# A change to a kernel

A Trainium2 kernel in Tile. Each change is traced through the code before it is run; then its result is given, and at the end why.

## The inputs

The reference program's inputs, by name, type and shape:

~~~text
L0_attn_x: float32 [4, 1024, 256]
L0_attn_w_attn: float32 [768, 256]
L0_attn_w_proj: float32 [256, 256]
L0_ffn_gate_w: float32 [8, 256]
L0_ffn_gate_b: float32 [8]
L0_ffn_expert_bias: float32 [8]
L0_ffn_w1: float32 [8, 256, 1024]
L0_ffn_b1: float32 [8, 1024]
L0_ffn_w2: float32 [8, 1024, 256]
L0_ffn_b2: float32 [8, 256]
~~~

## The kernel

This version passes the check below.

~~~python
from contextlib import ExitStack
import concourse.bass as bass
import concourse.tile as tile
from concourse import mybir
from concourse.masks import make_identity
from concourse._compat import with_exitstack
F32 = mybir.dt.float32
F16 = mybir.dt.float16
I32 = mybir.dt.int32
AF = mybir.ActivationFunctionType
ALU = mybir.AluOpType
AX = mybir.AxisListType
ET = mybir.EngineType
PSUM = bass.MemoryType.PSUM
DRAM = bass.MemoryType.DRAM
CAP = 6
SX = 2.0 ** 11
SNUM = 2.0 ** -25
ONE = 2.0 ** 10
EPS_LN = 1e-5
EPS_DEN = 1e-6
FLT_EXP = 0x7F800000
PRODUCTS = ((0, 0), (0, 1), (1, 0))
@with_exitstack
def kernel_body(
    ctx: ExitStack,
    tc: tile.TileContext,
    x: bass.AP,
    w_attn: bass.AP,
    w_proj: bass.AP,
    gate_w: bass.AP,
    gate_b: bass.AP,
    expert_bias: bass.AP,
    w1: bass.AP,
    b1: bass.AP,
    w2: bass.AP,
    b2: bass.AP,
    out: bass.AP,
):
    nc = tc.nc
    B, T, D = x.shape
    E, _, FF = w1.shape
    P = 128
    N = B * T
    NT = N // P
    TB = T // P
    KD = D // P
    KF = FF // P
    NP = D // 32
    BLK = 2 * P
    NJ = E * CAP
    xf = x.rearrange("b t d -> (b t) d")
    of = out.rearrange("b t d -> (b t) d")
    cp = ctx.enter_context(tc.tile_pool(name="const", bufs=1))
    dp = ctx.enter_context(tc.tile_pool(name="dram", bufs=1, space=DRAM))
    pstack = ctx.enter_context(ExitStack())
    ps = pstack.enter_context(tc.tile_pool(name="ps", bufs=1, space=PSUM))
    def psum(tag, name, dt=F32):
        return ps.tile([P, 512 if dt == F32 else 1024], dt, tag=tag, name=name, bufs={"B": 2}.get(tag, 1))
    idf = cp.tile([P, P], F32, name="idf")
    make_identity(nc, idf)
    idh = cp.tile([P, P], F16, name="idh")
    nc.vector.tensor_copy(idh, idf)
    ones = cp.tile([P, P], F32, name="ones")
    nc.vector.memset(ones, 1.0)
    onesh = cp.tile([P, P], F16, name="onesh")
    nc.vector.memset(onesh, 1.0)
    trih = cp.tile([P, P], F16, name="trih")
    nc.gpsimd.affine_select(trih, onesh, [[1, P]], ALU.is_gt, 0.0, base=0, channel_multiplier=-1)
    cmask = cp.tile([P, NP, 64], F32, name="cmask")
    nc.vector.memset(cmask, SNUM)
    for h in range(2):
        nc.gpsimd.affine_select(
            cmask[64 * h : 64 * h + 64], cmask[64 * h : 64 * h + 64],
            [[0, NP], [1, 64]], ALU.is_ge, 0.0, base=0, channel_multiplier=-1,
        )
    smask = cp.tile([P, 2, NP, 17], F32, name="smask")
    nc.vector.memset(smask, SNUM)
    nc.gpsimd.affine_select(
        smask, smask, [[0, 2], [-16, NP], [0, 17]], ALU.is_ge, 0.0, base=0, channel_multiplier=1
    )
    nc.gpsimd.affine_select(
        smask, smask, [[0, 2], [16, NP], [0, 17]], ALU.is_ge, 0.0, base=15, channel_multiplier=-1
    )
    mhalf = cp.tile([P, 8], F32, name="mhalf")
    nc.vector.memset(mhalf, -0.5)
    def pow2_rsqrt(dst, src, n, pool, nm):
        r = pool.tile([P, n], F32, name=f"p2r_{nm}")
        nc.gpsimd.tensor_tensor(r, src, mhalf[:, 0:n], ALU.pow)
        nc.vector.tensor_scalar(dst.bitcast(I32), r.bitcast(I32), FLT_EXP, None, ALU.bitwise_and)
    wqk = [cp.tile([P, KD, 3, 2, P], F16, name=f"wqkv{h}") for h in range(2)]
    wpj = [cp.tile([P, 2, D], F16, name=f"wpj{h}") for h in range(2)]
    wga = [cp.tile([P, KD, E], F16, name=f"wga{h}") for h in range(2)]
    scl = cp.tile([P, 8], F32, name="scl")
    cqk = cp.tile([P, 2], F32, name="cqk")
    sqk = cp.tile([P, 2], F32, name="sqk")
    cpj = cp.tile([P, 1], F32, name="cpj")
    cga = cp.tile([P, 1], F32, name="cga")
    epsd = cp.tile([P, 1], F32, name="epsd")
    gbt = cp.tile([P, E], F32, name="gbt")
    with tc.tile_pool(name="winit", bufs=1) as wi:
        wr = wi.tile([P, 6, D], F32, name="wr")
        nc.scalar.dma_start(wr, w_attn.rearrange("(c p) i -> p c i", p=P))
        wpr = wi.tile([P, 2, D], F32, name="wpr")
        nc.scalar.dma_start(wpr, w_proj.rearrange("(c p) i -> p c i", p=P))
        wgr = wi.tile([E, D], F32, name="wgr")
        nc.scalar.dma_start(wgr, gate_w)
        gb1 = wi.tile([P, E], F32, name="gb1")
        nc.scalar.dma_start(gb1, gate_b.rearrange("(o e) -> o e", o=1).to_broadcast((P, E)))
        nc.scalar.dma_start(gbt, expert_bias.rearrange("(o e) -> o e", o=1).to_broadcast((P, E)))
        nc.vector.tensor_tensor(gbt, gbt, gb1, ALU.add)
        rn = wi.tile([P, 9], F32, name="rn")
        nc.vector.memset(rn, 0.0)
        junk = wi.tile([P, D], F32, name="junk")
        for c in range(6):
            nc.scalar.activation(junk, wr[:, c, :], AF.Square, accum_out=rn[:, c : c + 1])
        for c in range(2):
            nc.scalar.activation(junk, wpr[:, c, :], AF.Square, accum_out=rn[:, 6 + c : 7 + c])
        nc.scalar.activation(junk[:E], wgr, AF.Square, accum_out=rn[:E, 8:9])
        rm = wi.tile([P, 5], F32, name="rm")
        nc.vector.tensor_reduce(rm[:, 0:4], rn[:, 0:8].rearrange("p (a b) -> p a b", b=2), AX.X, ALU.max)
        nc.vector.tensor_copy(rm[:, 4:5], rn[:, 8:9])
        ra = wi.tile([P, 8], F32, name="ra")
        nc.gpsimd.partition_all_reduce(ra[:, 0:5], rm, P, bass.bass_isa.ReduceOp.max)
        nc.vector.tensor_scalar(ra[:, 0:5], ra[:, 0:5], 1e-30, None, ALU.add)
        nc.vector.tensor_scalar(ra[:, 5:7], ra[:, 0:2], 512.0, 2.0, ALU.mult, ALU.add)
        nc.vector.memset(ra[:, 7:8], 1.0)
        pw = wi.tile([P, 8], F32, name="pw")
        pow2_rsqrt(pw, ra, 8, wi, "att")
        nc.vector.tensor_scalar(scl[:, 0:5], pw[:, 0:5], 2.0 ** 15, None, ALU.mult)
        ci = wi.tile([P, 5], F32, name="ci")
        nc.vector.reciprocal(ci, scl[:, 0:5])
        nc.vector.tensor_scalar(cqk, ci[:, 0:2], 1.0 / SX, None, ALU.mult)
        nc.vector.tensor_scalar(cga, ci[:, 4:5], 1.0 / SX, None, ALU.mult)
        nc.vector.tensor_scalar(sqk, pw[:, 5:7], 2.0 ** 15, None, ALU.mult)
        nc.vector.scalar_tensor_tensor(cpj, ci[:, 2:3], 16.0, ci[:, 3:4], ALU.mult, ALU.mult)
        nc.vector.scalar_tensor_tensor(epsd, sqk[:, 0:1], EPS_DEN * SNUM * ONE, sqk[:, 1:2], ALU.mult, ALU.mult)
        def split(pt, shp, hi, lo, col):
            nc.scalar.activation(hi, shp(pt), AF.Copy, scale=scl[:, col : col + 1])
            t = wi.tile([P, D], F32, name="wsp", bufs=2)
            nc.vector.tensor_scalar(t, pt, scl[:, col : col + 1], None, ALU.mult)
            nc.vector.tensor_tensor(lo, shp(t), hi, ALU.subtract)
        for k in range(KD):
            for t3 in range(3):
                pt = psum("VKTY"[(3 * k + t3) % 4], "ptw")[:, :D]
                for c in range(2):
                    nc.tensor.transpose(pt[:, c * P : (c + 1) * P], wr[:, 2 * t3 + c, k * P : (k + 1) * P], idf)
                split(
                    pt,
                    lambda a: a.rearrange("i (p o d) -> i o p d", o=2, d=16),
                    wqk[0][:, k, t3].rearrange("i o (p d) -> i o p d", d=16),
                    wqk[1][:, k, t3].rearrange("i o (p d) -> i o p d", d=16),
                    t3,
                )
        wpp = wi.tile([P, 2, 2, P], F32, name="wpp")
        for o in range(2):
            nc.vector.tensor_copy(
                wpp[:, :, o, :].rearrange("r c (p d) -> r c p d", d=16),
                wpr.rearrange("r c (p o d) -> r c p o d", o=2, d=16)[:, :, :, o, :],
            )
        for o in range(2):
            pt = psum("VK"[o], "ptp")[:, :D]
            for c in range(2):
                nc.tensor.transpose(pt[:, c * P : (c + 1) * P], wpp[:, c, o, :], idf)
            split(pt, lambda a: a, wpj[0][:, o, :], wpj[1][:, o, :], 3)
        pt = psum("V", "ptg")[:, : KD * E]
        for k in range(KD):
            nc.tensor.transpose(pt[:, k * E : (k + 1) * E], wgr[:, k * P : (k + 1) * P], idf[:E, :E])
        split2 = wi.tile([P, KD * E], F32, name="wsg")
        nc.vector.tensor_scalar(split2, pt, scl[:, 4:5], None, ALU.mult)
        nc.vector.tensor_copy(wga[0].rearrange("p k e -> p (k e)"), split2)
        nc.vector.tensor_tensor(
            wga[1].rearrange("p k e -> p (k e)"), split2, wga[0].rearrange("p k e -> p (k e)"), ALU.subtract
        )
    xres = cp.tile([P, NT, D], F32, name="xres")
    NR = 16
    xT = cp.tile([P, 2 * KD, NR * P], F16, name="xT")
    def ring(t, n=1):
        return slice((t % NR) * P, (t % NR) * P + n * P)
    xn_d = dp.tile([N, 2 * D], F16, name="xn_d")
    lgs = cp.tile([P, NT, E], F32, name="lgs")
    ec = ctx.enter_context(tc.tile_pool(name="ec", bufs=1))
    wps = [ctx.enter_context(tc.tile_pool(name="ewa", bufs=1))]
    sp = ctx.enter_context(tc.tile_pool(name="est", bufs=3))
    lctx = ctx.enter_context(ExitStack())
    lp = lctx.enter_context(tc.tile_pool(name="ln", bufs=3))
    XL = 4
    def load_x(g):
        nc.sync.dma_start(
            xres[:, g * XL : (g + 1) * XL, :], xf[g * XL * P : (g + 1) * XL * P, :].rearrange("(t p) d -> p t d", p=P)
        )
    def ln_stats(t0, n):
        st = lp.tile([P, n, 6], F32, name="st")
        mv = lp.tile([P, n, 2], F32, name="mv")
        for j in range(n):
            nc.vector.bn_stats(st[:, j, :], xres[:, t0 + j, :])
            nc.vector.bn_aggr(mv[:, j, :], st[:, j, :])
        ve = lp.tile([P, n], F32, name="ve")
        nc.vector.tensor_scalar(ve, mv[:, :, 1], EPS_LN, None, ALU.add)
        r0 = lp.tile([P, n], F32, name="r0")
        nc.gpsimd.tensor_tensor(r0, ve, mhalf[:, :n], ALU.pow)
        q0 = lp.tile([P, n], F32, name="q0")
        nc.vector.tensor_tensor(q0, r0, r0, ALU.mult)
        nc.vector.tensor_tensor(q0, q0, ve, ALU.mult)
        nc.vector.tensor_scalar(q0, q0, -0.5 * SX, 1.5 * SX, ALU.mult, ALU.add)
        rs = lp.tile([P, n], F32, name="rs")
        nc.vector.tensor_tensor(rs, r0, q0, ALU.mult)
        return mv, rs
    def ln_tile(t, mu, rs):
        xs = lp.tile([P, D], F32, name="xs")
        nc.vector.tensor_scalar(xs, xres[:, t, :], mu, rs, ALU.subtract, ALU.mult)
        xh = lp.tile([P, 2, D], F16, name="xh")
        nc.gpsimd.tensor_scalar(xh[:, 0, :], xs, 1.0, 0.0, ALU.mult, ALU.add)
        nc.vector.tensor_tensor(xh[:, 1, :], xs, xh[:, 0, :], ALU.subtract)
        nc.sync.dma_start(xn_d[t * P : (t + 1) * P, :], xh.rearrange("p h d -> p (h d)"))
        pt = psum("K", f"ptx{t}", F16)[:, : 4 * P].rearrange("p (c t) -> p c t", c=4)
        for c in range(4):
            nc.tensor.transpose(pt[:, c, :], xh[:, c // 2, (c % 2) * P : (c % 2 + 1) * P], idh)
        nc.scalar.copy(xT[:, :, ring(t)], pt)
    def gate_tile(t):
        lg = psum("T", f"lg{t}")[:, :E]
        i = 0
        for hx, hw in PRODUCTS:
            for k in range(KD):
                nc.tensor.matmul(
                    lg, xT[:, 2 * hx + k, ring(t)], wga[hw][:, k, :], start=(i == 0), stop=(i == 5)
                )
                i += 1
        nc.vector.scalar_tensor_tensor(lgs[:, t, :], lg, cga, gbt, ALU.mult, ALU.add)
    def ln_gen():
        for g in range(NT // 4):
            mv, rs = ln_stats(4 * g, 4)
            for j in range(4):
                ln_tile(4 * g + j, mv[:, j, 0:1], rs[:, j : j + 1])
                if 4 * g + j >= 1:
                    gate_tile(4 * g + j - 1)
                yield
        gate_tile(NT - 1)
        yield
    gidx = cp.tile([P, NJ], I32, name="gidx")
    sidx = cp.tile([P, NJ], I32, name="sidx")
    cnt = cp.tile([P, E], I32, name="cnt")
    def route_gen(rp):
        iot = rp.tile([P, P], F32, name="iot")
        nc.gpsimd.iota(iot, [[1, P]], base=0, channel_multiplier=0, allow_small_or_imprecise_dtypes=True)
        pid1 = rp.tile([P, 1], F32, name="pid1")
        nc.gpsimd.iota(pid1, [[0, 1]], base=1, channel_multiplier=1, allow_small_or_imprecise_dtypes=True)
        tid = rp.tile([P, NT], F32, name="tid")
        nc.gpsimd.iota(tid, [[1, NT]], base=0, channel_multiplier=0, allow_small_or_imprecise_dtypes=True)
        rev = rp.tile([P, NT, E], F32, name="rev")
        nc.gpsimd.iota(rev, [[0, NT], [-1, E]], base=E, channel_multiplier=0, allow_small_or_imprecise_dtypes=True)
        yield
        mx = rp.tile([P, NT], F32, name="mx")
        nc.vector.tensor_reduce(mx, lgs, AX.X, ALU.max)
        eq = rp.tile([P, NT, E], F32, name="eq")
        nc.vector.tensor_tensor(eq, lgs, mx.unsqueeze(2).to_broadcast((P, NT, E)), ALU.is_equal)
        yield
        nc.vector.tensor_tensor(eq, eq, rev, ALU.mult)
        fm = rp.tile([P, NT], F32, name="fm")
        nc.vector.tensor_reduce(fm, eq, AX.X, ALU.max)
        oh = rp.tile([P, NT, E], F16, name="oh")
        nc.vector.tensor_tensor(oh, rev, fm.unsqueeze(2).to_broadcast((P, NT, E)), ALU.is_equal)
        yield
        ohf = oh.rearrange("p t e -> p (t e)")
        prk = psum("T", "prk")[:, : NT * E]
        nc.tensor.matmul(prk, trih, ohf, start=True, stop=True)
        rk = rp.tile([P, NT, E], F32, name="rk")
        nc.vector.tensor_copy(rk, prk.rearrange("p (t e) -> p t e", e=E))
        pct = psum("T", "pct")[:, : NT * E]
        nc.tensor.matmul(pct, onesh, ohf, start=True, stop=True)
        ca = rp.tile([P, NT, E], F32, name="ca")
        nc.vector.tensor_copy(ca, pct.rearrange("p (t e) -> p t e", e=E))
        yield
        src = ca
        step = 1
        while step < NT:
            dst = rp.tile([P, NT, E], F32, name="scan", bufs=2)
            nc.vector.tensor_copy(dst[:, :step, :], src[:, :step, :])
            nc.vector.tensor_tensor(dst[:, step:, :], src[:, step:, :], src[:, : NT - step, :], ALU.add)
            src = dst
            step *= 2
            yield
        nc.vector.tensor_copy(cnt, src[:, NT - 1, :])
        nc.vector.tensor_tensor(rk, rk, src, ALU.add)
        nc.vector.tensor_tensor(rk, rk, ca, ALU.subtract)
        yield
        nc.vector.tensor_tensor(rk, rk, oh, ALU.mult)
        rank = rp.tile([P, NT], F32, name="rank")
        nc.vector.tensor_reduce(rank, rk, AX.X, ALU.add)
        yield
        ri = rp.tile([P, NT], I32, name="ri")
        nc.vector.tensor_copy(ri, rank)
        rq = rp.tile([P, NT], I32, name="rq")
        nc.vector.tensor_scalar(rq, ri, 7, None, ALU.logical_shift_right)
        qf = rp.tile([P, NT], F32, name="qf")
        nc.vector.tensor_copy(qf, rq)
        rl = rp.tile([P, NT], F32, name="rl")
        nc.vector.scalar_tensor_tensor(rl, qf, -128.0, rank, ALU.mult, ALU.add)
        yield
        jt = rp.tile([P, NT], F32, name="jt")
        nc.vector.tensor_scalar(jt, fm, -float(CAP), float(E * CAP), ALU.mult, ALU.add)
        nc.vector.tensor_tensor(jt, jt, qf, ALU.add)
        big = rp.tile([P, NT], F32, name="big")
        nc.vector.tensor_scalar(big, qf, CAP - 0.5, 4096.0, ALU.is_gt, ALU.mult)
        nc.vector.tensor_tensor(jt, jt, big, ALU.add)
        yield
        pf = rp.tile([P, 2 * NJ], F32, name="pf")
        CH = 8
        for c in range(0, NT, CH):
            cc = slice(c, c + CH)
            bt = rp.tile([P, CH, 2, NJ], F16, name="bt", bufs=2)
            at = rp.tile([P, CH, P], F16, name="at", bufs=2)
            nc.vector.tensor_tensor(
                at, iot.unsqueeze(1).to_broadcast((P, CH, P)), rl[:, cc].unsqueeze(2).to_broadcast((P, CH, P)),
                ALU.is_equal,
            )
            yield
            nc.vector.tensor_tensor(
                bt[:, :, 1, :], iot[:, :NJ].unsqueeze(1).to_broadcast((P, CH, NJ)),
                jt[:, cc].unsqueeze(2).to_broadcast((P, CH, NJ)), ALU.is_equal,
            )
            nc.vector.tensor_scalar(bt[:, :, 0, :], bt[:, :, 1, :], pid1, None, ALU.mult)
            nc.vector.tensor_tensor(
                bt[:, :, 1, :], bt[:, :, 1, :], tid[:, cc].unsqueeze(2).to_broadcast((P, CH, NJ)), ALU.mult
            )
            yield
            pp = psum("T", "pp")[:, : 2 * NJ]
            for t in range(CH):
                nc.tensor.matmul(
                    pp, at[:, t, :], bt[:, t, :, :].rearrange("p a j -> p (a j)"), start=(t == 0), stop=(t == CH - 1)
                )
            if c == 0:
                nc.vector.tensor_copy(pf, pp)
            else:
                nc.vector.tensor_tensor(pf, pf, pp, ALU.add)
            yield
        tk = rp.tile([P, NJ], F32, name="tk")
        nc.vector.scalar_tensor_tensor(tk, pf[:, NJ:], 128.0, pf[:, :NJ], ALU.mult, ALU.add)
        g0 = rp.tile([P, NJ], F32, name="g0")
        nc.vector.tensor_scalar(g0, tk, -1.0, 0.0, ALU.add, ALU.max)
        nc.vector.tensor_copy(gidx, g0)
        nc.vector.tensor_scalar(g0, tk, 0.5, 2.0 * N, ALU.is_lt, ALU.mult)
        nc.vector.tensor_tensor(g0, g0, tk, ALU.add)
        nc.vector.tensor_scalar(g0, g0, -1.0, None, ALU.add)
        nc.vector.tensor_copy(sidx, g0)
        yield
    b1t = ec.tile([P, E, KF], F32, name="b1t")
    nsq = ec.tile([P, E, 8], F32, name="nsq")
    ecs = ec.tile([P, E, 8], F32, name="ecs")
    bst = ec.tile([P, E, KF], F32, name="bst")
    WC = KD * FF
    WQ = WC // 2
    experts = {}
    def bias_gen():
        b1r = ec.tile([KF * E, P], F32, name="b1r")
        nc.scalar.dma_start(b1r, b1.rearrange("e (c f) -> (e c) f", f=P))
        nc.gpsimd.memset(nsq, 0.0)
        yield
        pb = psum("T", "pb")[:, : E * KF]
        nc.tensor.transpose(pb, b1r, idf[: KF * E, : KF * E])
        nc.vector.tensor_copy(b1t.rearrange("p e c -> p (e c)"), pb)
        yield
    def expert_gen(e):
        wp = wps[e % len(wps)]
        wh = wp.tile([P, 2 * WC], F16, name="wh")
        wl = wp.tile([P, 2 * WC], F16, name="wl")
        junk = ec.tile([P, WQ], F16, name="junke")
        sc = ecs[:, e, 0:3]
        s12 = ec.tile([P, 2], F32, name=f"s12_{e}")
        nc.scalar.activation(junk[:, :KF], b1t[:, e, :], AF.Square, scale=0.125, accum_out=nsq[:, e, 4:5])
        for m in range(2):
            quarters = []
            for i in range(2 * m, 2 * m + 2):
                wq = sp.tile([P, WQ], F32, name="wq")
                if m == 0:
                    nc.sync.dma_start(wq, w1[e, i * P : (i + 1) * P, :])
                else:
                    h = (i - 2) * (KF // 2) * P
                    nc.sync.dma_start(
                        wq.rearrange("p (k d) -> p k d", d=D),
                        w2[e, h : h + (KF // 2) * P, :].rearrange("(k p) d -> p k d", p=P),
                    )
                quarters.append(wq)
            yield
            for i in range(2):
                nc.scalar.activation(junk, quarters[i], AF.Square, accum_out=nsq[:, e, 2 * m + i : 2 * m + i + 1])
                yield
            n2 = ec.tile([P, 1], F32, name=f"n2_{e}_{m}")
            nc.vector.tensor_tensor(n2, nsq[:, e, 2 * m : 2 * m + 1], nsq[:, e, 2 * m + 1 : 2 * m + 2], ALU.add)
            if m == 0:
                nc.vector.tensor_tensor(n2, n2, nsq[:, e, 4:5], ALU.add)
            pn = psum("T", f"pn{e}_{m}")[:, 0:1]
            nc.tensor.matmul(pn, ones, n2, start=True, stop=True)
            n3 = ec.tile([P, 1], F32, name=f"n3_{e}_{m}")
            nc.vector.tensor_scalar(n3, pn, 1e-30, None, ALU.add)
            yield
            pow2_rsqrt(s12[:, m : m + 1], n3, 1, ec, f"e{e}_{m}")
            nc.vector.tensor_scalar(sc[:, m : m + 1], s12[:, m : m + 1], 2.0 ** 14, None, ALU.mult)
            if m == 0:
                nc.vector.tensor_scalar(bst[:, e, :], b1t[:, e, :], s12[:, 0:1], 2.0 ** 10, ALU.mult, ALU.mult)
            else:
                nc.vector.scalar_tensor_tensor(sc[:, 2:3], s12[:, 0:1], 2.0 ** 24, s12[:, 1:2], ALU.mult, ALU.mult)
                nc.vector.reciprocal(sc[:, 2:3], sc[:, 2:3])
            yield
            for i in range(2):
                qs_ = slice((2 * m + i) * WQ, (2 * m + i + 1) * WQ)
                col = sc[:, m : m + 1]
                nc.scalar.activation(wh[:, qs_], quarters[i], AF.Copy, scale=col)
                nc.vector.scalar_tensor_tensor(wl[:, qs_], quarters[i], col, wh[:, qs_], ALU.mult, ALU.subtract)
                yield
        experts[e] = dict(
            w1=[w[:, :WC].rearrange("p (k f) -> p k f", k=KD) for w in (wh, wl)],
            w2=[w[:, WC:].rearrange("p (k d) -> p k d", k=KF) for w in (wh, wl)],
            bs=bst[:, e, :], c2=ecs[:, e, 2:3],
        )
    actx = ctx.enter_context(ExitStack())
    fp = actx.enter_context(tc.tile_pool(name="attf", bufs=2))
    hp = actx.enter_context(tc.tile_pool(name="atth", bufs=2))
    yp = actx.enter_context(tc.tile_pool(name="atty", bufs=2))
    one = actx.enter_context(tc.tile_pool(name="atto", bufs=1))
    NST = 2
    qst = [one.tile([112, NP, BLK], F16, name=f"qst{i}") for i in range(NST)]
    kst = [one.tile([112, 2, NP, BLK], F16, name=f"kst{i}") for i in range(NST)]
    NV = 4
    vts = [[one.tile([P, 2, 2 * NP, 17], F16, name=f"v{i}_{h}") for h in range(2)] for i in range(NV)]
    for i in range(NST):
        nc.gpsimd.memset(qst[i], 0.0)
        nc.gpsimd.memset(kst[i], 0.0)
    for i in range(NV):
        for h in range(2):
            nc.gpsimd.memset(vts[i][h], 0.0)
        nc.gpsimd.memset(vts[i][0][0:64, 0, :, 16:17], ONE)
        nc.gpsimd.memset(vts[i][0][64:128, 1, :, 16:17], ONE)
    SW = 2 * NP * 17
    SH = NP * 17
    hls, kts, ahs, snap, pys, yhs, yTs, pSs = {}, {}, {}, {}, {}, {}, {}, {}
    def qk_part(g, t3):
        if t3 == 0:
            hls[g] = hp.tile([P, 2, 2, 2, BLK], F16, name="hl", bufs=4)
        hl = hls[g]
        tok = ring(2 * g, 2)
        pq = psum("A", f"pq{g}_{t3}").rearrange("p (o t) -> p o t", o=2)
        for o in range(2):
            i = 0
            for hw, hx in PRODUCTS:
                for k in range(KD):
                    nc.tensor.matmul(
                        pq[:, o, :], wqk[hw][:, k, t3, o, :], xT[:, 2 * hx + k, tok], start=(i == 0), stop=(i == 5)
                    )
                    i += 1
        ex = fp.tile([P, 2, BLK], F32, name="ex")
        nc.scalar.activation(ex, pq, AF.Exp, scale=cqk[:, t3 : t3 + 1])
        nc.gpsimd.tensor_scalar(ex, ex, 1.0, -1.0, ALU.min, ALU.add)
        nc.vector.scalar_tensor_tensor(ex, pq, cqk[:, t3 : t3 + 1], ex, ALU.mult, ALU.max)
        ff = fp.tile([P, 2, BLK], F32, name="ff")
        nc.scalar.activation(ff, ex, AF.Identity, scale=sqk[:, t3 : t3 + 1], bias=sqk[:, t3 : t3 + 1])
        nc.gpsimd.tensor_scalar(hl[:, 0, :, t3, :], ff, 1.0, 0.0, ALU.mult, ALU.add)
        nc.vector.tensor_tensor(hl[:, 1, :, t3, :], ff, hl[:, 0, :, t3, :], ALU.subtract)
    def stack_part(g):
        hl = hls[g]
        dd = dp.tile([2, 2, 2, P, BLK], F16, name="qk_d", bufs=3)
        nc.sync.dma_start(dd.rearrange("h o s r t -> r (h o s) t"), hl.rearrange("r h o s t -> r (h o s) t"))
        qs, ks = qst[g % NST], kst[g % NST]
        for o in range(2):
            for j in range(3):
                rw = slice(64 * o + 16 * j, 64 * o + 16 * j + 16)
                nc.sync.dma_start(qs[rw], dd[(0, 0, 1)[j], o, 0].rearrange("(p d) t -> d p t", d=16))
                nc.sync.dma_start(ks[rw, o], dd[(0, 1, 0)[j], o, 1].rearrange("(p d) t -> d p t", d=16))
    def v_part(t):
        vt = vts[t % NV]
        pv = psum("V", f"pv{t}")[:, : 2 * P].rearrange("p (c f) -> p c f", c=2)
        for c in range(2):
            r0 = ring(t).start + 64 * c
            cs = slice(r0, r0 + 64)
            for o in range(2):
                i = 0
                for hx, hw in PRODUCTS:
                    for k in range(KD):
                        nc.tensor.matmul(
                            pv[64 * o : 64 * o + 64, c, :], xT[:, 2 * hx + k, cs], wqk[hw][:, k, 2, o, :],
                            start=(i == 0), stop=(i == 5),
                        )
                        i += 1
        for o in range(2):
            rw = slice(64 * o, 64 * o + 64)
            pvo = pv[rw].rearrange("p c (q e) -> p (c q) e", e=16)
            nc.scalar.mul(vt[0][rw, o, :, 0:16], pvo, 2.0 ** -15)
            nc.vector.scalar_tensor_tensor(
                vt[1][rw, o, :, 0:16], pvo, 2.0 ** -15, vt[0][rw, o, :, 0:16], ALU.mult, ALU.subtract
            )
    def ktr_part(t):
        hl, tl = hls[t // 2], t % 2
        pk = psum("K", f"pk{t}", F16)[:, : 4 * P].rearrange("p (h c f) -> p h c f", h=2, c=2)
        for h in range(2):
            for c in range(2):
                for o in range(2):
                    nc.tensor.transpose(
                        pk[64 * o : 64 * o + 64, h, c, :],
                        hl[:, h, o, 1, tl * P + 64 * c : tl * P + 64 * c + 64], idh,
                    )
        kts[t] = yp.tile([P, 2, 2, P], F16, name="kt", bufs=3)
        nc.scalar.copy(kts[t], pk)
    def score_part(t, c):
        g, tl = t // 2, t % 2
        qs, ks = qst[g % NST], kst[g % NST]
        lt = slice(tl * P + 64 * c, tl * P + 64 * c + 64)
        pc = psum("B", f"pc{t}_{c}").rearrange("p (q t) -> p q t", q=NP)
        for q in range(NP):
            for o in range(2):
                nc.tensor.matmul(pc[64 * o : 64 * o + 64, q, :], ks[:, o, q, lt], qs[:, q, lt], start=True, stop=True)
        sc = fp.tile([P, NP, 64], F32, name="sc", bufs=3)
        nc.vector.tensor_tensor(sc, pc, cmask, ALU.mult)
        ah = hp.tile([P, NP, 64], F16, name="ah", bufs=4)
        al = hp.tile([P, NP, 64], F16, name="al", bufs=4)
        nc.scalar.copy(ah, sc)
        nc.gpsimd.tensor_tensor(al, sc, ah, ALU.subtract)
        ahs[t, c] = (ah, al)
    def state_part(t, c):
        ch = 2 * (t % TB) + c
        if ch == 2 * TB - 1:
            return
        if ch == 0:
            pSs[0] = psum("S", f"pS{t}")[:, :SW]
        pS, kt, vt = pSs[0], kts[t], vts[t % NV]
        for i, (hk, hv) in enumerate(PRODUCTS):
            nc.tensor.matmul(
                pS.rearrange("p (o f) -> p o f", o=2), kt[:, hk, c, :],
                vt[hv][:, :, c * NP : (c + 1) * NP, :].rearrange("p o q e -> p o (q e)"),
                start=(ch == 0 and i == 0), stop=(i == 2), skip_group_check=(ch > 0),
            )
        sf = yp.tile([P, SW], F32, name="sf")
        nc.vector.tensor_tensor(sf, pS, smask.rearrange("p o q e -> p (o q e)"), ALU.mult)
        sh = [yp.tile([P, SW], F16, name=f"sh{h}", bufs=4) for h in range(2)]
        nc.scalar.copy(sh[0], sf)
        nc.gpsimd.tensor_tensor(sh[1], sf, sh[0], ALU.subtract)
        snap[t, c] = sh
    def y_part(t, c):
        ch = 2 * (t % TB) + c
        g, tl = t // 2, t % 2
        if c == 0:
            pys[t] = psum("Y", f"py{t}")[:, :SW].rearrange("p (o q e) -> p o q e", o=2, e=17)
        py, hl, vt = pys[t], hls[g], vts[t % NV]
        lt = slice(tl * P + 64 * c, tl * P + 64 * c + 64)
        rw = slice(64 * c, 64 * c + 64)
        first = True
        if ch > 0:
            sh = snap.pop((t, 0) if c == 1 else (t - 1, 1))
            for o in range(2):
                for hq, hs in PRODUCTS:
                    nc.tensor.matmul(
                        py[rw, o].rearrange("p q e -> p (q e)"), hl[:, hq, o, 0, lt],
                        sh[hs][:, o * SH : (o + 1) * SH], start=first, stop=False,
                    )
                    first = False
        aa = ahs.pop((t, c))
        for q in range(NP):
            for i, (ha, hv) in enumerate(PRODUCTS):
                nc.tensor.matmul(
                    py[rw, :, q, :], aa[ha][:, q, :], vt[hv][:, :, c * NP + q, :],
                    start=first, stop=(q == NP - 1 and i == 2),
                )
                first = False
        if c == 0:
            return
        pyf = pys.pop(t).rearrange("p o q e -> p (o q) e")
        dn = yp.tile([P, 2 * NP], F32, name="dn")
        nc.vector.tensor_scalar(dn, pyf[:, :, 16], epsd, 1.0 / ONE, ALU.add, ALU.mult)
        nc.vector.reciprocal(dn, dn)
        yf = yp.tile([P, 2 * NP, 16], F32, name="yf")
        nc.vector.tensor_tensor(yf, pyf[:, :, 0:16], dn.unsqueeze(2).to_broadcast((P, 2 * NP, 16)), ALU.mult)
        yh = yp.tile([P, 2, D], F16, name="yh")
        yff = yf.rearrange("p q e -> p (q e)")
        nc.gpsimd.tensor_scalar(yh[:, 0, :], yff, 1.0, 0.0, ALU.mult, ALU.add)
        nc.vector.tensor_tensor(yh[:, 1, :], yff, yh[:, 0, :], ALU.subtract)
        yhs[t] = yh
    def ytr_part(t):
        yh = yhs.pop(t)
        pt = psum("T", f"pyt{t}", F16)[:, : 4 * P].rearrange("p (c t) -> p c t", c=4)
        for c in range(4):
            nc.tensor.transpose(pt[:, c, :], yh[:, c // 2, (c % 2) * P : (c % 2 + 1) * P], idh)
        yTs[t] = yp.tile([P, 4, P], F16, name="yT")
        nc.scalar.copy(yTs[t], pt)
    def proj_part(t):
        yT = yTs.pop(t)
        po = psum("T", f"po{t}")[:, :D]
        i = 0
        for hy, hw in PRODUCTS:
            for o in range(2):
                nc.tensor.matmul(po, yT[:, 2 * hy + o, :], wpj[hw][:, o, :], start=(i == 0), stop=(i == 5))
                i += 1
        nc.vector.scalar_tensor_tensor(xres[:, t, :], po, cpj, xres[:, t, :], ALU.mult, ALU.add)
    def take(gen, n):
        for _ in range(n):
            if next(gen, "done") == "done":
                return False
        return True
    for g in range(NT // XL):
        load_x(g)
    ln = ln_gen()
    take(ln, 4)
    ln_done = 4
    rctx = ExitStack()
    def later():
        rp = rctx.enter_context(tc.tile_pool(name="rt", bufs=1))
        yield from bias_gen()
        yield from route_gen(rp)
        yield from expert_gen(0)
    bg = later()
    def on(t, f, *a):
        if 0 <= t < NT:
            f(t, *a)
    for n in range(-4, NT + 2):
        on(n + 1, score_part, 0)
        on(n + 1, state_part, 0)
        on(n, y_part, 0)
        if n % 2 == 0 and 0 <= n // 2 + 2 < NT // 2:
            qk_part(n // 2 + 2, 0)
        elif n % 2 == 1 and 0 <= (n + 3) // 2 < NT // 2:
            qk_part((n + 3) // 2, 1)
            stack_part((n + 3) // 2)
        on(n + 1, score_part, 1)
        on(n + 1, state_part, 1)
        on(n, y_part, 1)
        on(n - 1, ytr_part)
        on(n + 2, v_part)
        on(n + 2, ktr_part)
        on(n - 1, proj_part)
        while ln_done < min(NT + 1, n + 14):
            take(ln, 1)
            ln_done += 1
            if ln_done > 2 * (n + 4) + 7:
                break
        if ln_done > NT:
            take(bg, 3)
    for _ in bg:
        pass
    rctx.close()
    actx.close()
    lctx.close()
    pstack.close()
    ps = ctx.enter_context(tc.tile_pool(name="ps2", bufs=1, space=PSUM))
    def psum(tag, name, dt=F32):
        return ps.tile(
            [P, 512 if dt == F32 else 1024], dt, tag=tag, name=name, bufs={"H": 4, "Y": 2}.get(tag, 1)
        )
    yt_d = dp.tile([N, D], F32, name="yt_d")
    ec2 = ctx.enter_context(tc.tile_pool(name="ec2", bufs=1))
    wps.append(ctx.enter_context(tc.tile_pool(name="ewb", bufs=1)))
    tp = ctx.enter_context(tc.tile_pool(name="et", bufs=3))
    b2t = ec2.tile([P, E, D], F32, name="b2t")
    nc.scalar.dma_start(
        b2t.rearrange("p e d -> p (e d)"), b2.rearrange("(o e) d -> o (e d)", o=1).to_broadcast((P, E * D))
    )
    engines = (ET.PE, ET.Activation, ET.DVE)
    NYO = 4
    yos = [ec2.tile([P, D], F32, name=f"yo{i}") for i in range(NYO)]
    for y in yos:
        nc.gpsimd.memset(y, 0.0)
    scatters = []
    def gather_tile(j):
        xg = tp.tile([P, 2 * D], F16, name="xg", bufs=6)
        nc.gpsimd.indirect_dma_start(
            out=xg, out_offset=None, in_=xn_d[:, :],
            in_offset=bass.IndirectOffsetOnAxis(ap=gidx[:, j : j + 1], axis=0),
        )
        return xg
    def transpose_tile(j, xg):
        pt = psum("T", f"pxt{j}", F16)[:, : 4 * P].rearrange("p (c t) -> p c t", c=4)
        for c in range(4):
            nc.tensor.transpose(pt[:, c, :], xg[:, c * P : (c + 1) * P], idh)
        xgt = tp.tile([P, 4, P], F16, name="xgt")
        nc.scalar.copy(xgt, pt)
        return xgt
    def ffn_tile(w, xgt, yo, j):
        hf = tp.tile([P, KF, P], F32, name="hf", bufs=2)
        hs = [tp.tile([P, KF, P], F16, name=f"hs{h}", bufs=2) for h in range(2)]
        for c in range(KF):
            ph = psum("H", f"ph{j}_{c}")[:, :P]
            i = 0
            for hw, hx in PRODUCTS:
                for k in range(KD):
                    nc.tensor.matmul(
                        ph, w["w1"][hw][:, k, c * P : (c + 1) * P], xgt[:, 2 * hx + k, :], start=(i == 0), stop=(i == 5)
                    )
                    i += 1
            nc.scalar.activation(hf[:, c, :], ph, AF.Relu, bias=w["bs"][:, c : c + 1], scale=2.0 ** -15)
            if c % 2 == 1:
                cs = slice(c - 1, c + 1)
                nc.vector.tensor_copy(hs[0][:, cs, :], hf[:, cs, :])
                nc.vector.tensor_tensor(hs[1][:, cs, :], hf[:, cs, :], hs[0][:, cs, :], ALU.subtract)
        py = psum("Y", f"pye{j}")[:, :D]
        i = 0
        for c in range(KF):
            for hh, hw in PRODUCTS:
                nc.tensor.matmul(py, hs[hh][:, c, :], w["w2"][hw][:, c, :], start=(i == 0), stop=(i == 3 * KF - 1))
                i += 1
        nc.vector.scalar_tensor_tensor(yo, py, w["c2"], w["b2"], ALU.mult, ALU.add)
    def scatter_tile(j, yo):
        ins = nc.gpsimd.indirect_dma_start(
            out=yt_d[:, :], out_offset=bass.IndirectOffsetOnAxis(ap=sidx[:, j : j + 1], axis=0), in_=yo,
            in_offset=None, bounds_check=N - 1, oob_is_err=False,
        )
        for s in scatters:
            tc.declare_no_dep(ins.ins, s.ins, reason="the tiles scatter to distinct rows")
        scatters.append(ins)
    GA = 4
    xgs = {j: gather_tile(j) for j in range(GA)}
    xgts = {0: transpose_tile(0, xgs.pop(0))}
    for e in range(E):
        w = dict(experts.pop(e), b2=b2t[:, e, :])
        ne = nc.values_load(cnt[0:1, e : e + 1], engines=engines, min_val=0, max_val=N)
        nxt = expert_gen(e + 1) if e + 1 < E else iter(())
        for i in range(CAP):
            j = e * CAP + i
            if j + GA < NJ:
                xgs[j + GA] = gather_tile(j + GA)
            if j + 1 < NJ:
                xgts[j + 1] = transpose_tile(j + 1, xgs.pop(j + 1))
            yo = yos[j % NYO]
            xgt = xgts.pop(j)
            if i < 2:
                ffn_tile(w, xgt, yo, j)
            else:
                with tc.If(ne > i * P):
                    ffn_tile(w, xgt, yo, j)
            scatter_tile(j, yo)
            take(nxt, 4)
        for _ in nxt:
            pass
    with tc.tile_pool(name="fin", bufs=4) as op:
        for c in range(NT // 2):
            ya = op.tile([P, 2, D], F32, name="ya")
            rows = slice(c * 2 * P, (c + 1) * 2 * P)
            nc.sync.dma_start(ya, yt_d[rows, :].rearrange("(t p) d -> p t d", p=P))
            nc.vector.tensor_tensor(ya, ya, xres[:, 2 * c : 2 * c + 2, :], ALU.add)
            nc.scalar.dma_start(of[rows, :].rearrange("(t p) d -> p t d", p=P), ya)
_INS = [
    "L0_attn_x", "L0_attn_w_attn", "L0_attn_w_proj", "L0_ffn_gate_w", "L0_ffn_gate_b",
    "L0_ffn_expert_bias", "L0_ffn_w1", "L0_ffn_b1", "L0_ffn_w2", "L0_ffn_b2",
]
_OUTS = [((4, 1024, 256), "float32")]
def kernel(**inputs):
    import numpy as _np
    import concourse.bacc as _bacc
    import concourse.tile as _tile
    from concourse import mybir as _mybir
    from concourse.bass_utils import run_bass_kernel_spmd as _run
    nc = _bacc.Bacc("TRN2", target_bir_lowering=False, num_devices=1)
    arrays, args = {}, []
    for name in _INS:
        a = _np.ascontiguousarray(inputs[name])
        arrays[f"in_{name}_dram"] = a
        args.append(nc.dram_tensor(f"in_{name}_dram", a.shape, _mybir.dt.from_np(a.dtype), kind="ExternalInput").ap())
    for i, (shape, dtype) in enumerate(_OUTS):
        dt = _mybir.dt.from_np(_np.dtype(dtype))
        args.append(nc.dram_tensor(f"out_{i}_dram", shape, dt, kind="ExternalOutput").ap())
    with _tile.TileContext(nc) as tc:
        kernel_body(tc, *args)
    r = _run(nc, [arrays], core_ids=[0])
    got = tuple(r.results[0][f"out_{i}_dram"] for i in range(len(_OUTS)))
    return got[0]
~~~

## The check

Each version is built for the chip and then run in the instruction-level simulator with its race detector on. The run must end, and the outputs must be finite and agree with the reference within bounds. A version can fail by a data race, a semaphore race, a deadlock, NaN or inf, wrong values, a read of memory that it has not written, or a refusal by the build. The simulator fills memory that was never written with NaN and refuses most reads of bytes that still belong to an earlier tile. Tile gives a tile its slot at its first write; tiles of one tag take their slots in the order in which the code first writes them, while other ready work may be reordered; a deadlock over slots is found when the kernel is built. The race detector takes semaphore waits and drains, with what follows from them, as order. Queue order serves between TensorE's matmuls and transposes, except in the row-tile case below; on another engine it does not order a compute instruction's write after an earlier compute instruction's read, whatever the distance. It also counts as data races, when nothing orders them, two engines on one PSUM bank and 32-partition quadrant, reads included; two matmuls from different row tiles of one tiling mode into one bank and quadrant; and two Pool instructions in which different Q7 cores both read or both write the same 16 partitions, the cores being counted from each operand's start partition. A wait on an engine's compute instruction covers its earlier compute instructions. Most reads of SBUF or PSUM bytes last written under another tensor's name are refused, padding included.

## Change 1, to the kernel above

~~~diff
--- before.py
+++ after.py
@@ -189,30 +189,42 @@
         nc.sync.dma_start(
             xres[:, g * XL : (g + 1) * XL, :], xf[g * XL * P : (g + 1) * XL * P, :].rearrange("(t p) d -> p t d", p=P)
         )
-    def ln_stats(t0, n):
-        st = lp.tile([P, n, 6], F32, name="st")
-        mv = lp.tile([P, n, 2], F32, name="mv")
-        for j in range(n):
-            nc.vector.bn_stats(st[:, j, :], xres[:, t0 + j, :])
-            nc.vector.bn_aggr(mv[:, j, :], st[:, j, :])
-        ve = lp.tile([P, n], F32, name="ve")
-        nc.vector.tensor_scalar(ve, mv[:, :, 1], EPS_LN, None, ALU.add)
-        r0 = lp.tile([P, n], F32, name="r0")
-        nc.gpsimd.tensor_tensor(r0, ve, mhalf[:, :n], ALU.pow)
-        q0 = lp.tile([P, n], F32, name="q0")
-        nc.vector.tensor_tensor(q0, r0, r0, ALU.mult)
-        nc.vector.tensor_tensor(q0, q0, ve, ALU.mult)
+    lns = {}
+    def ln_stats(t):
+        g, j = t // 4, t % 4
+        if j == 0:
+            lns[g] = dict(
+                st=lp.tile([P, 4, 6], F32, name="st"), mv=lp.tile([P, 4, 2], F32, name="mv", bufs=4),
+                rs=lp.tile([P, 4], F32, name="rs", bufs=4),
+            )
+        d = lns[g]
+        nc.vector.bn_stats(d["st"][:, j, :], xres[:, t, :])
+        nc.vector.bn_aggr(d["mv"][:, j, :], d["st"][:, j, :])
+        if j == 3:
+            d["ve"] = lp.tile([P, 4], F32, name="ve")
+            nc.vector.tensor_scalar(d["ve"], d["mv"][:, :, 1], EPS_LN, None, ALU.add)
+            d["r0"] = lp.tile([P, 4], F32, name="r0")
+            nc.gpsimd.tensor_tensor(d["r0"], d["ve"], mhalf[:, :4], ALU.pow)
+    def ln_rstd(g):
+        d = lns[g]
+        q0 = lp.tile([P, 4], F32, name="q0")
+        nc.vector.tensor_tensor(q0, d["r0"], d["r0"], ALU.mult)
+        nc.vector.tensor_tensor(q0, q0, d["ve"], ALU.mult)
         nc.vector.tensor_scalar(q0, q0, -0.5 * SX, 1.5 * SX, ALU.mult, ALU.add)
-        rs = lp.tile([P, n], F32, name="rs")
-        nc.vector.tensor_tensor(rs, r0, q0, ALU.mult)
-        return mv, rs
-    def ln_tile(t, mu, rs):
+        nc.vector.tensor_tensor(d["rs"], d["r0"], q0, ALU.mult)
+    def ln_norm(t):
+        d, j = lns[t // 4], t % 4
         xs = lp.tile([P, D], F32, name="xs")
-        nc.vector.tensor_scalar(xs, xres[:, t, :], mu, rs, ALU.subtract, ALU.mult)
+        nc.vector.tensor_scalar(xs, xres[:, t, :], d["mv"][:, j, 0:1], d["rs"][:, j : j + 1], ALU.subtract, ALU.mult)
         xh = lp.tile([P, 2, D], F16, name="xh")
         nc.gpsimd.tensor_scalar(xh[:, 0, :], xs, 1.0, 0.0, ALU.mult, ALU.add)
+        lns["xs", t], lns["xh", t] = xs, xh
+    def ln_lo(t):
+        xs, xh = lns.pop(("xs", t)), lns["xh", t]
         nc.vector.tensor_tensor(xh[:, 1, :], xs, xh[:, 0, :], ALU.subtract)
         nc.sync.dma_start(xn_d[t * P : (t + 1) * P, :], xh.rearrange("p h d -> p (h d)"))
+    def ln_tr(t):
+        xh = lns.pop(("xh", t))
         pt = psum("K", f"ptx{t}", F16)[:, : 4 * P].rearrange("p (c t) -> p c t", c=4)
         for c in range(4):
             nc.tensor.transpose(pt[:, c, :], xh[:, c // 2, (c % 2) * P : (c % 2 + 1) * P], idh)
@@ -227,16 +239,6 @@
                 )
                 i += 1
         nc.vector.scalar_tensor_tensor(lgs[:, t, :], lg, cga, gbt, ALU.mult, ALU.add)
-    def ln_gen():
-        for g in range(NT // 4):
-            mv, rs = ln_stats(4 * g, 4)
-            for j in range(4):
-                ln_tile(4 * g + j, mv[:, j, 0:1], rs[:, j : j + 1])
-                if 4 * g + j >= 1:
-                    gate_tile(4 * g + j - 1)
-                yield
-        gate_tile(NT - 1)
-        yield
     gidx = cp.tile([P, NJ], I32, name="gidx")
     sidx = cp.tile([P, NJ], I32, name="sidx")
     cnt = cp.tile([P, E], I32, name="cnt")
@@ -433,11 +435,10 @@
         nc.gpsimd.memset(vts[i][0][64:128, 1, :, 16:17], ONE)
     SW = 2 * NP * 17
     SH = NP * 17
-    hls, kts, ahs, snap, pys, yhs, yTs, pSs = {}, {}, {}, {}, {}, {}, {}, {}
-    def qk_part(g, t3):
+    exs, hls, kts, ahs, snap, pys, yhs, yTs, pSs, scs, sfs, pvs, yfs = {}, {}, {}, {}, {}, {}, {}, {}, {}, {}, {}, {}, {}
+    def qk_pe(g, t3):
         if t3 == 0:
             hls[g] = hp.tile([P, 2, 2, 2, BLK], F16, name="hl", bufs=4)
-        hl = hls[g]
         tok = ring(2 * g, 2)
         pq = psum("A", f"pq{g}_{t3}").rearrange("p (o t) -> p o t", o=2)
         for o in range(2):
@@ -448,25 +449,33 @@
                         pq[:, o, :], wqk[hw][:, k, t3, o, :], xT[:, 2 * hx + k, tok], start=(i == 0), stop=(i == 5)
                     )
                     i += 1
+        col = slice(t3, t3 + 1)
         ex = fp.tile([P, 2, BLK], F32, name="ex")
-        nc.scalar.activation(ex, pq, AF.Exp, scale=cqk[:, t3 : t3 + 1])
-        nc.gpsimd.tensor_scalar(ex, ex, 1.0, -1.0, ALU.min, ALU.add)
-        nc.vector.scalar_tensor_tensor(ex, pq, cqk[:, t3 : t3 + 1], ex, ALU.mult, ALU.max)
-        ff = fp.tile([P, 2, BLK], F32, name="ff")
-        nc.scalar.activation(ff, ex, AF.Identity, scale=sqk[:, t3 : t3 + 1], bias=sqk[:, t3 : t3 + 1])
-        nc.gpsimd.tensor_scalar(hl[:, 0, :, t3, :], ff, 1.0, 0.0, ALU.mult, ALU.add)
-        nc.vector.tensor_tensor(hl[:, 1, :, t3, :], ff, hl[:, 0, :, t3, :], ALU.subtract)
-    def stack_part(g):
+        nc.scalar.activation(ex, pq, AF.Exp, scale=cqk[:, col])
+        x1 = fp.tile([P, 2, BLK], F32, name="x1")
+        nc.scalar.activation(x1, pq, AF.Identity, scale=cqk[:, col], bias=1.0)
+        exs[g, t3] = (ex, x1)
+    def qk_phi(g, t3):
+        ex, x1 = exs[g, t3]
+        nc.vector.scalar_tensor_tensor(ex, ex, 1.0, x1, ALU.min, ALU.max)
+        nc.scalar.activation(hls[g][:, 0, :, t3, :], ex, AF.Copy, scale=sqk[:, t3 : t3 + 1])
+    def qk_lo(g, t3):
+        ex, _ = exs.pop((g, t3))
         hl = hls[g]
-        dd = dp.tile([2, 2, 2, P, BLK], F16, name="qk_d", bufs=3)
-        nc.sync.dma_start(dd.rearrange("h o s r t -> r (h o s) t"), hl.rearrange("r h o s t -> r (h o s) t"))
-        qs, ks = qst[g % NST], kst[g % NST]
+        nc.vector.scalar_tensor_tensor(
+            hl[:, 1, :, t3, :], ex, sqk[:, t3 : t3 + 1], hl[:, 0, :, t3, :], ALU.mult, ALU.subtract
+        )
+        dd = dp.tile([2, 2, P, BLK], F16, name=f"qk_d{t3}", bufs=3)
+        nc.sync.dma_start(dd.rearrange("h o r t -> r h o t"), hl[:, :, :, t3, :])
+        dst = qst[g % NST] if t3 == 0 else kst[g % NST]
         for o in range(2):
             for j in range(3):
                 rw = slice(64 * o + 16 * j, 64 * o + 16 * j + 16)
-                nc.sync.dma_start(qs[rw], dd[(0, 0, 1)[j], o, 0].rearrange("(p d) t -> d p t", d=16))
-                nc.sync.dma_start(ks[rw, o], dd[(0, 1, 0)[j], o, 1].rearrange("(p d) t -> d p t", d=16))
-    def v_part(t):
+                h = ((0, 0, 1), (0, 1, 0))[t3][j]
+                nc.sync.dma_start(
+                    dst[rw] if t3 == 0 else dst[rw, o], dd[h, o].rearrange("(p d) t -> d p t", d=16)
+                )
+    def v_pe(t):
         vt = vts[t % NV]
         pv = psum("V", f"pv{t}")[:, : 2 * P].rearrange("p (c f) -> p c f", c=2)
         for c in range(2):
@@ -481,10 +490,16 @@
                             start=(i == 0), stop=(i == 5),
                         )
                         i += 1
+        pvs[t] = []
         for o in range(2):
             rw = slice(64 * o, 64 * o + 64)
             pvo = pv[rw].rearrange("p c (q e) -> p (c q) e", e=16)
             nc.scalar.mul(vt[0][rw, o, :, 0:16], pvo, 2.0 ** -15)
+            pvs[t].append(pvo)
+    def v_lo(t):
+        vt = vts[t % NV]
+        for o, pvo in enumerate(pvs.pop(t)):
+            rw = slice(64 * o, 64 * o + 64)
             nc.vector.scalar_tensor_tensor(
                 vt[1][rw, o, :, 0:16], pvo, 2.0 ** -15, vt[0][rw, o, :, 0:16], ALU.mult, ALU.subtract
             )
@@ -510,6 +525,9 @@
                 nc.tensor.matmul(pc[64 * o : 64 * o + 64, q, :], ks[:, o, q, lt], qs[:, q, lt], start=True, stop=True)
         sc = fp.tile([P, NP, 64], F32, name="sc", bufs=3)
         nc.vector.tensor_tensor(sc, pc, cmask, ALU.mult)
+        scs[t, c] = sc
+    def score_split(t, c):
+        sc = scs.pop((t, c))
         ah = hp.tile([P, NP, 64], F16, name="ah", bufs=4)
         al = hp.tile([P, NP, 64], F16, name="al", bufs=4)
         nc.scalar.copy(ah, sc)
@@ -530,6 +548,11 @@
             )
         sf = yp.tile([P, SW], F32, name="sf")
         nc.vector.tensor_tensor(sf, pS, smask.rearrange("p o q e -> p (o q e)"), ALU.mult)
+        sfs[t, c] = sf
+    def state_split(t, c):
+        if (t, c) not in sfs:
+            return
+        sf = sfs.pop((t, c))
         sh = [yp.tile([P, SW], F16, name=f"sh{h}", bufs=4) for h in range(2)]
         nc.scalar.copy(sh[0], sf)
         nc.gpsimd.tensor_tensor(sh[1], sf, sh[0], ALU.subtract)
@@ -571,10 +594,12 @@
         yh = yp.tile([P, 2, D], F16, name="yh")
         yff = yf.rearrange("p q e -> p (q e)")
         nc.gpsimd.tensor_scalar(yh[:, 0, :], yff, 1.0, 0.0, ALU.mult, ALU.add)
+        yhs[t] = (yh, yff)
+    def y_lo(t):
+        yh, yff = yhs[t]
         nc.vector.tensor_tensor(yh[:, 1, :], yff, yh[:, 0, :], ALU.subtract)
-        yhs[t] = yh
     def ytr_part(t):
-        yh = yhs.pop(t)
+        yh, _ = yhs.pop(t)
         pt = psum("T", f"pyt{t}", F16)[:, : 4 * P].rearrange("p (c t) -> p c t", c=4)
         for c in range(4):
             nc.tensor.transpose(pt[:, c, :], yh[:, c // 2, (c % 2) * P : (c % 2 + 1) * P], idh)
@@ -596,9 +621,6 @@
         return True
     for g in range(NT // XL):
         load_x(g)
-    ln = ln_gen()
-    take(ln, 4)
-    ln_done = 4
     rctx = ExitStack()
     def later():
         rp = rctx.enter_context(tc.tile_pool(name="rt", bufs=1))
@@ -609,31 +631,52 @@
     def on(t, f, *a):
         if 0 <= t < NT:
             f(t, *a)
-    for n in range(-4, NT + 2):
-        on(n + 1, score_part, 0)
-        on(n + 1, state_part, 0)
-        on(n, y_part, 0)
-        if n % 2 == 0 and 0 <= n // 2 + 2 < NT // 2:
-            qk_part(n // 2 + 2, 0)
-        elif n % 2 == 1 and 0 <= (n + 3) // 2 < NT // 2:
-            qk_part((n + 3) // 2, 1)
-            stack_part((n + 3) // 2)
-        on(n + 1, score_part, 1)
-        on(n + 1, state_part, 1)
-        on(n, y_part, 1)
-        on(n - 1, ytr_part)
-        on(n + 2, v_part)
-        on(n + 2, ktr_part)
-        on(n - 1, proj_part)
-        while ln_done < min(NT + 1, n + 14):
-            take(ln, 1)
-            ln_done += 1
-            if ln_done > 2 * (n + 4) + 7:
-                break
-        if ln_done > NT:
-            take(bg, 3)
-    for _ in bg:
-        pass
+    def ln_ahead(t):
+        on(t, ln_stats)
+        if t % 4 == 0 and 0 < t <= NT:
+            ln_rstd(t // 4 - 1)
+    with tc.manual_schedule():
+        L0, LS = 9, 15
+        for t in range(LS - 5):
+            ln_ahead(t)
+        for t in range(L0 - 5):
+            ln_norm(t)
+            ln_lo(t)
+            ln_tr(t)
+        for n in range(-5, NT + 2):
+            qg, qt = (n + 5) // 2, (n + 5) % 2
+            has_q = qg < NT // 2
+            on(n + 1, score_part, 0)
+            on(n + 1, state_part, 0)
+            on(n - 1, ytr_part)
+            on(n + 1, score_split, 0)
+            on(n + 1, state_split, 0)
+            on(n, y_part, 0)
+            on(n + L0, ln_norm)
+            ln_ahead(n + LS)
+            if has_q:
+                qk_pe(qg, qt)
+            on(n - 1, proj_part)
+            on(n + 1, score_part, 1)
+            on(n + 1, state_part, 1)
+            on(n + L0, ln_lo)
+            if has_q:
+                qk_phi(qg, qt)
+            on(n + 1, score_split, 1)
+            on(n + 1, state_split, 1)
+            on(n, y_part, 1)
+            if has_q:
+                qk_lo(qg, qt)
+            on(n + 2, v_pe)
+            on(n + 2, ktr_part)
+            on(n + 2, v_lo)
+            on(n, y_lo)
+            on(n + L0, ln_tr)
+            on(n + L0 - 1, gate_tile)
+            if n + L0 - 1 > NT:
+                take(bg, 5)
+        for _ in bg:
+            pass
     rctx.close()
     actx.close()
     lctx.close()
~~~

### Trace

1. Hunks, in order.
- LN hunk: `ln_stats`, `ln_rstd`, `ln_norm`, `ln_lo` and `ln_tr` replace the group form. `mv` and `rs` get 4 bufs. Touches `xT`, `xn_d`, PSUM K.
- `ln_gen` removed, with its calls to `gate_tile`.
- `qk_part` and `stack_part` become `qk_pe`, `qk_phi`, `qk_lo`. `x1` replaces `ff`; `qk_d0` and `qk_d1` replace `qk_d`. Writes `qst` and `kst`.
- `v_part` becomes `v_pe` and `v_lo` on PSUM V; score and state gain split stages; `y_lo` is taken out of `y_part`.
- The main loop is rewritten under `tc.manual_schedule()`, with `L0, LS = 9, 15` and n from -5 to 33 (NT = 32).

2. LN statistics. Is `rs` written before `ln_norm` reads it? The prologue runs `ln_ahead(0..9)`, so `ln_rstd(0)` comes at t=4 and `ln_rstd(1)` at t=8. `ln_norm(0..3)` follow. At n=-5 `ln_norm(4)` uses group 1, ready. `ln_rstd(2)` comes from `ln_ahead(12)` at n=-3, and `ln_norm(8)` at n=-1. For the last group, `ln_ahead(32)` at n=17 satisfies `0 < t <= NT` and gives `ln_rstd(7)`; `ln_norm(28)` is at n=19. `mv` of group g is last read at n=4g-6 and its slot is reused at n=4g+1. This holds.

3. The xT ring has 16 tiles. Tile t is written at n=t-9, or in the prologue for t<4. It is read by the gate at n=t-8, by qk at n=2g-5 and 2g-4, and by v at n=t-2. Tile t+16 arrives at n=t+7, later than all of them. For g=2 at n=-1, tiles 4 and 5 were written at n=-5 and n=-4. This is safe.

4. Who calls `gate_tile`? The old `ln_gen` called `gate_tile(4 * g + j - 1)` for each tile and finally `gate_tile(NT - 1)`. In the new code the only call is `on(n + L0 - 1, gate_tile)`. At n=-5 its argument is -5+9-1 = 3. At n=-4 it is 4; at n=23 it is 31. The prologue `for t in range(L0 - 5)` calls `ln_norm`, `ln_lo` and `ln_tr` for tiles 0, 1, 2, 3 and no gate. So `gate_tile(0)`, `gate_tile(1)` and `gate_tile(2)` are never issued.

5. Does anything else write `lgs[:, 0:3, :]`? `lgs` is created by `cp.tile([P, NT, E], F32, name="lgs")`. No memset follows, and its only writer is `nc.vector.scalar_tensor_tensor(lgs[:, t, :], lg, cga, gbt, ...)` inside `gate_tile`. The reader is `nc.vector.tensor_reduce(mx, lgs, AX.X, ALU.max)` in `route_gen`, over all 32 tiles, and then the `is_equal` against `mx`. `bg` starts at n=25, since `n + L0 - 1 > NT` needs n+8 > 32. So columns of tiles 0 to 2 are read although no instruction of this kernel wrote them. That is certain on every schedule. Further on, NaN logits match no expert, so those tokens may be missing from `sidx` and rows of `yt_d` may stay unwritten too.

6. The `qst` slots, with NST=2. `qk_lo(g, 0)` runs at n=2g-5 and writes `qst[g % NST]` in the same trip. For g=2 that is n=-1, into `qst[0]`. Score of tile 0 (n=-1) is issued earlier in the trip. Score of tile 1, also group 0, is issued at n=0 and reads `qst[0]`, by then holding group 2's q. The old `stack_part(g)` ran at n=2g-3, after score of tile 2g-3 at n=2g-4. For `kst`, `qk_lo(2, 1)` at n=0 follows both scores of tile 1, so that side holds. The q side gives finite wrong scores for odd tiles; for g=15 this is n=25 against tile 27 at n=26. It is a second certain fault, but it stops nothing and would show only in the output comparison.

7. Could a slot cycle stop the build first? In code order:
- `hl` has 4 bufs: group g is last read at n=2g+1 and reused at n=2g+3.
- `sh` has 4 bufs: at `state_split(n+1, 0)` live are (n-1,1), (n,0), (n,1), (n+1,0), exactly 4. `y_part(n, 0)` then frees one before `state_split(n+1, 1)`.
- `ah` and `al` hold at most 3 of 4. `xs`, `xh`, `ex`, `x1`, `sc` and `sf` end within a trip. `yh` lives from n to n+1 with 2 bufs, and `kt` spans two trips of 3 bufs.
- PSUM A is emptied by two activations in `qk_pe`; V by `v_lo` before the next `v_pe`; K by `nc.scalar.copy` in both users; every T tile by its own function; Y within one trip; S at the batch turn, after ch=14.
No cycle appears.

8. Legality and arithmetic. `nc.vector.scalar_tensor_tensor(ex, ex, 1.0, x1, ALU.min, ALU.max)` has both inputs in SBUF at partition 0. max(min(exp z, 1), z+1) equals the old ELU plus one. The ScalarE activations read PSUM, which the Trainium skill's "PSUM — Partial Sum Buffer" page allows. `bias=1.0` is an immediate; that page set describes scale and bias as immediates or pointers, though how the builder supplies it is not printed. `ff` had the shape and bufs of `x1`, so space barely moves. `v_lo` reads `vt[0]` after `nc.scalar.mul` through ordinary tile dependencies, and those reads and writes are visible to Tile.

9. Weighing. No refusal, cycle or race is visible ahead of the data faults. Two are certain: the early overwrite of `qst`, silent until the final comparison, and the read of three unwritten tiles of `lgs`, met while routing runs. The second is met first. It would surface as a read of never-written memory, with NaN as its other face. The forecast is a failure at that read.

Verdict before the run: it reads memory that it has not written, or goes out of bounds (chance of passing: 3 in 100).

### Result

The version read memory that it had not written, or went out of bounds.

~~~text
RuntimeError: Attempt to read data for sbuf tensor lgs_214 (id: 50) accessed memory that's partially uninitialized
~~~

## Trying a fix

Steps 4 and 5 found it: the message's `lgs_214` is `lgs`, partially uninitialized in tiles 0 to 2. The prologue must gate them. Step 6 found the hidden `qst` overwrite; moving both query and key stages one trip later supplies the missing order without another buffer.

~~~diff
--- before.py
+++ after.py
@@ -644,7 +644,9 @@
             ln_lo(t)
             ln_tr(t)
+            if t >= 1:
+                gate_tile(t - 1)
         for n in range(-5, NT + 2):
-            qg, qt = (n + 5) // 2, (n + 5) % 2
-            has_q = qg < NT // 2
+            qg, qt = (n + 4) // 2, (n + 4) % 2
+            has_q = 0 <= qg < NT // 2
             on(n + 1, score_part, 0)
             on(n + 1, state_part, 0)
~~~

The prologue gates tiles 0 to 2 and n=-5 gates tile 3, so all 32 columns of `lgs` are written. Group g's q now arrives at n=2g-4, after the last score of group g-2, and k at n=2g-3, before `ktr_part` at n=2g-2. The xT ring and `hl` still have slack. What remains is a fault hidden behind the stopped run, such as a race in the new order; none shows in the code. Chance of passing: 88 in 100.

The patched version passed the check.

The run confirms that the patched version is accepted, by the check alone, since it was not run on a chip. It cures both faults, but no run tried either part of the patch alone, so the `qst` fault rests on the code and no run showed it. The patch gives up one trip of lead for the query and key stages, though step 6 found the key side sound. By the code, a third `qst` slot with its own modulus would keep that lead, if SBUF has room for it.

## Why change 1 failed

The deciding rule is the check's: no read before a write. Before the change `ln_gen` kept it, by gating every tile up to `NT - 1` before routing read the buffer.

The second fault falls under another rule: Tile keeps conflicting accesses to one buffer in the order of the code. A write issued ahead of a score that still needs the older queries is therefore ordered, raises no race, and gives that score the wrong data. `stack_part`, issued at n=2g-3, protected both sides.

A chip would be harmed too, by the code: 3 × 128 = 384 tokens would be routed by whatever bytes lay in `lgs`. Not run.

The trace in hindsight. The forecast was right. Step 4 decided it by evaluating `n + L0 - 1` at n=-5 and finding that the prologue has no gate; step 5 closed it with the sole writer of `lgs`. The result does not test the arithmetic of step 8, whose note on `bias=1.0` rested on unprinted builder code, though the build got past it. The second fault, in step 6, recounts correctly. The failing run stopped without showing it, and the patched version does not have it; its pass bears out the values of the rewritten phi.

To carry over. When a generator that covered every tile is replaced by a skewed loop with a prologue, evaluate each stage's index at the first and last trip and add the prologue's calls, so that every tile has each stage once, and so that the stages that write a buffer have covered every tile before a reader takes the whole buffer. Then, for each reused slot, set the trip of its next write against the trip of its last read, and where the two trips are the same, their order within it.
